# A change to a kernel

A Trainium2 kernel in Tile. Each change is traced through the code before it is run; then its result is given, and at the end why.

## The inputs

The reference program's inputs, by name, type and shape:

~~~text
x: float32 [16, 256, 256]
itok_B_0_6: int32 [16]
L0_cond_down_w: float32 [8, 256, 128]
L0_cond_down_b: float32 [8, 128]
L0_cond_up_w: float32 [8, 128, 256]
L0_cond_up_b: float32 [8, 256]
L0_cond_ln_g: float32 [8, 256]
L0_cond_ln_b: float32 [8, 256]
L0_ffn_gate_w: float32 [256, 8]
L0_ffn_gate_b: float32 [8]
L0_ffn_sh_w1: float32 [256, 1024]
L0_ffn_sh_b1: float32 [1024]
L0_ffn_sh_w2: float32 [1024, 256]
L0_ffn_sh_b2: float32 [256]
L0_ffn_ew1: float32 [8, 256, 1024]
L0_ffn_eb1: float32 [8, 1024]
L0_ffn_ew2: float32 [8, 1024, 256]
L0_ffn_eb2: float32 [8, 256]
~~~

## The kernel

This version passes the check below. Parts that the changes do not touch are left out, as marked.

~~~python
from contextlib import ExitStack, nullcontext
import concourse.bass as bass
import concourse.tile as tile
from concourse import mybir
from concourse.bass import ds
from concourse.masks import make_identity
from concourse._compat import with_exitstack
F32 = mybir.dt.float32
F16 = mybir.dt.float16
I32 = mybir.dt.int32
AF = mybir.ActivationFunctionType
ALU = mybir.AluOpType
AX = mybir.AxisListType
PSUM = bass.MemoryType.PSUM
DRAM = bass.MemoryType.DRAM
P = 128
NB = 16
S = 256
D = 256
FF = 1024
E = 8
NT = NB * S
NTILE = NT // P
NC = FF // P
KC = D // P
BLK = 256
NSTAT = 2
NFULL = 32 - NSTAT * E
STREAM = (0, (NFULL + 2) // 3, (NFULL + 2) // 3 + (NFULL + 1) // 3)
NHALF = 24
SURE = 5
TOP_AT = 18
# ... lines 33 to 39 stand in the diff
TG = 1024
P0_AT = 3
RATIO = 1.2
N_ACT = 10
N_TAB = 3
TINY = 75
N_AHEAD = 16
ALT = (3, 5, 7)
# ... lines 48 to 50 left out
POOLED = tuple(range(0, NB, 2))
# ... lines 52 to 56 left out
WCOLS = O_W2 + 2 * NC * D
TAILF = 11 + D
EXP_MASK = 0x7F800000
S_BITS = float((127 + 14 + 127) << 23)
R_BITS = float(14 << 23)
ROOT_S_BITS = float(204 << 23)
ROOT_R_BITS = float(50 << 23)
LN_EPS = 1e-5
RSQRT_SEED = float(0x5F3759DF)
@with_exitstack
def adapter_moe_kernel(
    ctx: ExitStack,
    tc: tile.TileContext,
    x: bass.AP,
    xT: bass.AP,
    ids: bass.AP,
    adp: bass.AP,
    rows: bass.AP,
    lngb: bass.AP,
    gate_w: bass.AP,
    gate_b: bass.AP,
    ew: bass.AP,
    eb2: bass.AP,
    sb2: bass.AP,
    out: bass.AP,
):
    nc = tc.nc
    keep = ctx.enter_context(tc.tile_pool(name="keep", bufs=1))
    hp = ctx.enter_context(tc.tile_pool(name="hp", bufs=2))
    dp = ctx.enter_context(tc.tile_pool(name="dp", bufs=1, space=DRAM))
    ps_a = ctx.enter_context(tc.tile_pool(name="ps_a", bufs=3, space=PSUM))
    ps_y = ctx.enter_context(tc.tile_pool(name="ps_y", bufs=1, space=PSUM))
    early = ctx.enter_context(ExitStack())
# ... lines 90 to 98 stand in the diff
    xlnT = const([P, NB, 2, KC, S], F16, "xlnT")
    wsh = const([P, WCOLS], F16, "wsh")
    tsh = const([P, 11], F32, "tsh")
    L = const([P, NTILE, E], F32, "L")
    oh = const([P, 2, NTILE, E], F32, "oh")
    m1 = const([P, NTILE], F32, "m1")
    sli = const([P, 2, NTILE], I32, "sli")
    tst = [const([P, TAILF], F32, f"tst{i}") for i in range(NBUF)]
    ident = const([P, P], F16, "ident")
    make_identity(nc, ident)
    def pow2_scales(m, s_bits, r_bits):
        n = m.shape[1]
        e = hp.tile([P, n], I32, tag=f"p2e{n}", name=f"p2e{n}")
        nc.vector.tensor_scalar(m, m, 1e-18, None, ALU.max)
        nc.vector.tensor_scalar(e, m.bitcast(I32), EXP_MASK, None, ALU.bitwise_and)
        nc.vector.tensor_scalar(s_bits.bitcast(I32), e, -1.0, S_BITS, ALU.mult, ALU.add)
        nc.vector.tensor_scalar(r_bits.bitcast(I32), e, R_BITS, None, ALU.subtract)
    def pow2_root_ops(v, s_bits, r_bits):
        n = v.shape[1]
        e = hp.tile([P, n], I32, tag=f"p2e{n}", name=f"p2e{n}")
        V = nc.vector
        return (
            lambda: V.tensor_scalar(v, v, 1e-36, None, ALU.max),
            lambda: V.tensor_scalar(
                e, v.bitcast(I32), 24, 23, ALU.logical_shift_right, ALU.logical_shift_left
            ),
            lambda: V.tensor_scalar(
                s_bits.bitcast(I32), e, -1.0, ROOT_S_BITS, ALU.mult, ALU.add
            ),
            lambda: V.tensor_scalar(r_bits.bitcast(I32), e, ROOT_R_BITS, None, ALU.add),
        )
    def pow2_root_scales(v, s_bits, r_bits):
        for f in pow2_root_ops(v, s_bits, r_bits):
            f()
    def allmax(dst, src):
        nc.gpsimd.partition_all_reduce(dst, src, P, bass.bass_isa.ReduceOp.max)
# ... lines 135 to 141 stand in the diff
    hbound = const([P, 1], F32, "hbound")
    mx = const([P, 2], F32, "mx")
    sx = const([P, 2], F32, "sx")
    rx = const([P, 2], F32, "rx")
    rlog = const([P, 1], F32, "rlog")
    gw = const([P, 2, KC, E], F16, "gw")
    def x_scales():
        nc.vector.tensor_reduce(amx0[:, 0:1], gb_t[:, 0:16], AX.X, ALU.max, apply_absolute_value=True)
        nc.vector.tensor_reduce(amx0[:, 1:2], gb_t[:, 16:32], AX.X, ALU.max, apply_absolute_value=True)
        nc.vector.tensor_reduce(amx0[:, 2:3], gw32, AX.XY, ALU.max, apply_absolute_value=True)
        allmax(amx, amx0)
        nc.vector.tensor_tensor(hbound, amx[:, 0:1], amx[:, 1:2], ALU.add)
        nc.vector.scalar_tensor_tensor(
            hbound, hbound, 2.0 * 256.0 * 256.0, hbound, ALU.mult, ALU.mult
        )
        nc.vector.tensor_scalar(mx[:, 0:1], amx[:, 0:1], 16.0, amx[:, 1:2], ALU.mult, ALU.add)
        nc.vector.tensor_copy(mx[:, 1:2], amx[:, 2:3])
        pow2_scales(mx, sx, rx)
        nc.vector.tensor_tensor(rlog, rx[:, 0:1], rx[:, 1:2], ALU.mult)
        nc.vector.tensor_scalar(gw[:, 0], gw32, sx[:, 1:2], None, ALU.mult)
        nc.vector.scalar_tensor_tensor(
            gw[:, 1], gw32, sx[:, 1:2], gw[:, 0], ALU.mult, ALU.subtract
        )
    pooled = []
    def anchor(ins):
        pooled[:] = [getattr(ins, "ins", ins)]
    def rsqrt(pool, r, var, n):
        V = nc.vector
        t = pool.tile([P, n], F32, tag=f"rs_t{n}", name="rs_t")
        a = pool.tile([P, n], F32, tag=f"rs_a{n}", name="rs_a")
        V.tensor_scalar(a, var, LN_EPS, None, ALU.add)
        yield
        V.tensor_scalar(
            r.bitcast(I32), a.bitcast(I32), -0.5, RSQRT_SEED, ALU.mult, ALU.add
        )
        yield
        for _ in range(3):
            V.scalar_tensor_tensor(t, r, -0.5, r, ALU.mult, ALU.mult)
            yield
            V.tensor_tensor(t, t, a, ALU.mult)
            yield
            V.scalar_tensor_tensor(r, t, 1.5, r, ALU.add, ALU.mult)
# ... lines 184 to 187 left out
    pyt = [ps_y.tile([P, 2, D], F32, tag=f"py{t}", name=f"py{t}") for t in range(2)]
# ... lines 189 to 191 left out
    def halves(w):
        return w[:, O_W1 : O_W1 + 2 * KC * FF], w[:, O_W2 : O_W2 + 2 * NC * D]
    def mlp_steps(xin, w, tail, evac, nt=2, act_hi=False, hh=None):
        n_tok = nt * P
        if hh is None:
            hh = hp.tile([P, 2, NC, BLK], F16, tag="hh", name="hh")
# ... lines 198 to 200 left out
        def g1(c):
# ... lines 202 to 215 left out
            nc.scalar.activation(
# ... lines 217 to 220 left out
                scale=tail[:, 8:9],
            )
            if c % 4 == 3:
                hi = hh[:, 0, c - 3 : c + 1, 0:n_tok]
                h4 = h32[:, :, 0:n_tok]
                if act_hi:
                    nc.scalar.activation(hi, h4, AF.Copy, scale=tail[:, 9:10])
                else:
                    nc.vector.tensor_scalar(hi, h4, tail[:, 9:10], None, ALU.mult)
                later.append(
                    lambda: nc.vector.scalar_tensor_tensor(
                        hh[:, 1, c - 3 : c + 1, 0:n_tok], h4, tail[:, 9:10], hi,
                        ALU.mult, ALU.subtract,
                    )
                )
        def g2(c):
# ... lines 237 to 240 left out
            q, t = c // 2 // nt * 2 + c % 2, c // 2 % nt
            seq = [
                (hl, wl, k)
                for k in range(q * 2, q * 2 + 2)
                for hl, wl in ((0, 0), (0, 1), (1, 0))
            ]
            for i, (hl, wl, k) in enumerate(seq):
                mm = nc.tensor.matmul(
                    py[t],
                    hh[:, hl, k, t * P : (t + 1) * P],
# ... lines 251 to 254 left out
                last_mm[:] = [getattr(mm, "ins", mm)]
            if q == 3 and c % 2:
                later.append(lambda: evac(t, py[t]))
        return g1, g2, nt
    pend = []
    last_mm = []
    later = []
    def settle(n):
        ins = None
        for f in later[:n]:
            ins = f()
            ins = getattr(ins, "ins", ins)
        del later[:n]
        return ins
    def unit_steps(unit):
        g1, g2, nt = unit
        prev, pn = pend.pop() if pend else (None, 0)
        pend.append((g2, nt))
# ... lines 273 to 284 left out
    def flush():
        g2, nt = pend.pop()
        settle(9)
        for c in range(4 * nt):
            g2(c)
        settle(9)
    def shared_unit(b, act_hi=False):
        def evac(t, py):
            dst = base[:, 2 * b + t, :]
            nc.vector.scalar_tensor_tensor(dst, py, tsh[:, 10:11], dst, ALU.mult, ALU.add)
        return mlp_steps(xlnT[:, b], halves(wsh), tsh, evac, act_hi=act_hi)
# ... lines 296 to 298 left out
    junk = [xlnT[:, NB - 2 : NB].rearrange("p b l k s -> p (b l k s)")]
    def alloc_wst(pool):
        i = len(wst)
        wst.append(pool.tile([P, WCOLS], F16, tag=f"wst{i}", name=f"wst{i}", bufs=1))
    def prep_half(e, h):
        n = 2056 - 8 * h
        if e in ALT:
            o = h * 2 * 2056
            t = xlnT.rearrange("p b l k s -> p (b l k s)")[:, o : o + 2 * n].bitcast(F32)
        else:
            t = wp.tile([P, 2056], F32, tag="wf", name="wf", bufs=2)
# ... lines 310 to 313 left out
    class Prep:
# ... lines 315 to 326 left out
        def bmax(self):
            nc.vector.tensor_reduce(
                self.m0[:, 1:2], self.wf[0][:, 2048:2056], AX.X, ALU.max,
# ... lines 330 to 333 left out
        def hscale_step(self, i):
            m = self.m
            if i == 0:
                nc.vector.scalar_tensor_tensor(
                    m[:, 1:2], m[:, 1:2], 2.0, m[:, 1:2], ALU.mult, ALU.mult
                )
            else:
                nc.vector.scalar_tensor_tensor(
                    m[:, 1:2], m[:, 0:1], hbound, m[:, 1:2], ALU.mult, ALU.add
# ... lines 343 to 350 left out
        def tail1(self, tl):
            nc.vector.tensor_copy(tl[:, 0:8], self.wf[0][:, 2048:2056])
            nc.vector.tensor_tensor(tl[:, 8:9], rx[:, 0:1], self.rc[:, 0:1], ALU.mult)
            nc.vector.tensor_copy(tl[:, 9:10], self.sc[:, 1:2])
        def tail2(self, tl):
            rc = self.rc
            ins = nc.vector.tensor_tensor(tl[:, 10:11], rc[:, 1:2], rc[:, 2:3], ALU.mult)
            return getattr(ins, "ins", ins)
# ... lines 359 to 373 left out
        def hi(self, h):
            w, o = self.weights(), (O_W1, O_W2)[h]
            n = 2048 // HIP
            for i in range(HIP):
                ins = nc.scalar.activation(
                    w[:, o + i * n : o + (i + 1) * n], self.wf[h][:, i * n : (i + 1) * n],
                    AF.Copy, scale=self.sc[:, 2 * h : 2 * h + 1],
                )
            return getattr(ins, "ins", ins)
        def lo_steps(self, h):
            w, o = self.weights(), (O_W1, O_W2)[h]
            n = 2048 // LOP
            for i in range(LOP):
                ins = nc.vector.scalar_tensor_tensor(
# ... lines 388 to 390 left out
                    ALU.mult, ALU.subtract,
                )
                yield getattr(ins, "ins", ins)
        def lo(self, h):
            return list(self.lo_steps(h))[-1]
        def split_steps(self):
            e, tail = self.e, tst[self.e % NBUF]
            nc.vector.tensor_copy(tail[:, 0:11], self.tl)
            nc.sync.dma_start(tail[:, 11 : 11 + D], eb2[e : e + 1, :].partition_broadcast(P))
# ... lines 400 to 407 left out
    def run(steps):
        for _ in steps:
# ... lines 410 to 414 left out
    def load_xT(ap, b):
        xTt = ap.tile([P, KC, S], F32, tag="xTt", name="xTt", bufs=4)
        nc.sync.dma_start(xTt, xT[b])
        return xTt
    def adapter_load(ap, b, early=None, xTt=None):
        xt = ap.tile([P, 2, D], F32, tag="xt", name="xt", bufs=6)
        nc.sync.dma_start(xt, x[b * S : (b + 1) * S, :].rearrange("(t p) d -> p t d", p=P))
        if xTt is None:
            xTt = load_xT(ap, b)
        if early is not None:
            early()
# ... lines 426 to 442 stand in the diff
                pz, wa[:, k * P : (k + 1) * P], xTt[:, k, :], start=k == 0, stop=k == KC - 1
            )
        zT = ap.tile([P, S], F32, tag="zT", name="zT")
        return zT, lambda: nc.scalar.activation(zT, pz, AF.Relu, bias=wa[:, 512:513])
    def adapter_up(loaded, zT):
        wa = loaded[2]
        py = ps_t.tile([P, 2, D], F32, tag="pt", name="pya")
        for t in range(2):
            nc.tensor.matmul(
                py[:, t, :], zT[:, t * P : (t + 1) * P], wa[:, 256:512], start=True, stop=True
            )
        return py
    def adapter_stats(ap, loads, pys):
        n = len(loads)
        st = ap.tile([P, 2 * n, 6], F32, tag=f"st{n}", name="st")
        mv = ap.tile([P, 2 * n, 2], F32, tag=f"mv{n}", name="mv")
        rstd = ap.tile([P, 2 * n], F32, tag=f"rstd{n}", name="rstd")
        for i in range(n):
            y = loads[i][0]
            nc.vector.tensor_tensor(y, pys[i], y, ALU.add)
            yield 600
            for t in range(2):
                nc.vector.bn_stats(st[:, 2 * i + t, :], y[:, t, :])
                yield 335
        for j in range(2 * n):
            nc.vector.bn_aggr(mv[:, j, :], st[:, j, :])
# ... lines 469 to 502 stand in the diff
        pt = ps_t.tile([P, 2, KC, S], F16, tag="pt", name="ptx")
        for t in range(2):
            for l in range(2):
# ... lines 506 to 512 stand in the diff
        return lambda: nc.scalar.activation(xlnT[:, b], pt, AF.Copy)
    turned = []
    def gate(b):
        pg = ps_t.tile([P, 2, E], F32, tag="pt", name="pg")
        for t in range(2):
            tok = slice(t * P, (t + 1) * P)
            seq = [(xl, wl, k) for k in range(KC) for xl, wl in ((0, 0), (0, 1), (1, 0))]
            for i, (xl, wl, k) in enumerate(seq):
                nc.tensor.matmul(
                    pg[:, t, :], xlnT[:, b, xl, k, tok], gw[:, wl, k, :],
                    start=i == 0, stop=i == len(seq) - 1,
                )
        return lambda: nc.vector.scalar_tensor_tensor(
            L[:, 2 * b : 2 * b + 2, :], pg, rlog,
            gateb_b.unsqueeze(1).broadcast_to([P, 2, E]), ALU.mult, ALU.add,
        )
    room = base[:, NTILE - 1, :].bitcast(I32)
    scratch = []
    def iota_f(n, name, base=0, step=1, cm=0, dt=F32):
        if dt is I32:
            ti = const([P, n], I32, name)
        else:
            o = sum(scratch)
            ti = room[:, o : o + n]
            scratch.append(n)
        nc.gpsimd.iota(ti, pattern=[[step, n]], base=base, channel_multiplier=cm)
        if dt is I32:
            return ti
        tf = const([P, n], dt, name)
# ... lines 542 to 551 stand in the diff
    nc.vector.memset(ones, 1.0)
    mc = const([P, len(GRPS) + 1, E], F16, "mc")
    nc.vector.memset(mc[:, 0, :], 0.0)
    def route_top(rp, g):
        V = nc.vector
        j0, GRP = G0[g], GRPS[g]
        TJ = [P, GRP, E]
        js = slice(j0, j0 + GRP)
        rev_b = rev8.unsqueeze(1).broadcast_to(TJ)
        def rt(shape, dt, name):
            return rp.tile(shape, dt, tag=name, name=name)
        def first_max(src, m, o):
            i = rt([P, GRP], F32, "imax")
            t = rt(TJ, F32, "fm")
            V.tensor_reduce(m, src, AX.X, ALU.max)
            yield
            V.tensor_tensor(t, src, m.unsqueeze(2).broadcast_to(TJ), ALU.is_ge)
            yield
            V.tensor_tensor(t, t, rev_b, ALU.mult)
            yield
            V.tensor_reduce(i, t, AX.X, ALU.max)
            yield
            V.tensor_tensor(o, rev_b, i.unsqueeze(2).broadcast_to(TJ), ALU.is_equal)
# ... lines 575 to 577 left out
        L2 = rt(TJ, F32, "L2")
        V.scalar_tensor_tensor(L2, oh[:, 0, js, :], -3.0e38, Lg, ALU.mult, ALU.add)
        yield
        m2 = rt([P, GRP], F32, "m2")
        yield from first_max(L2, m2, oh[:, 1, js, :])
        M = rt(TJ, F16, "M")
        V.tensor_tensor(M, oh[:, 0, js, :], oh[:, 1, js, :], ALU.add)
        yield
        ms = rt([P, E], F32, "ms")
        V.tensor_reduce(ms, M.rearrange("p j e -> p e j"), AX.X, ALU.add)
        yield
        V.tensor_tensor(mc[:, g + 1, :], mc[:, g, :], ms, ALU.add)
# ... lines 590 to 598 left out
    def route_slots(rp, g, M):
        V = nc.vector
        j0, GRP = G0[g], GRPS[g]
        TJ = [P, GRP, E]
        js = slice(j0, j0 + GRP)
        def rt(shape, dt, name):
            return rp.tile(shape, dt, tag=name, name=name)
        pr = ps_t.tile(TJ, F32, tag="pt", name="pr")
        nc.tensor.matmul(pr, ltri, M, start=True, stop=False)
        for j in range(GRP - 1):
            n = GRP - 1 - j
            nc.tensor.matmul(
                pr[:, j + 1 :, :], ones, M[:, j : j + 1, :].broadcast_to([P, n, E]),
                start=False, stop=False,
            )
        nc.tensor.matmul(
            pr, ones, mc[:, g : g + 1, :].broadcast_to(TJ), start=False, stop=True
        )
        slot = rt(TJ, F32, "slot")
        V.tensor_tensor(slot, pr, vbase.unsqueeze(1).broadcast_to(TJ), ALU.add)
        yield
        t2 = rt([P, 2, GRP, E], F32, "t2")
        V.tensor_tensor(
            t2, oh[:, :, js, :], slot.unsqueeze(1).broadcast_to([P, 2, GRP, E]), ALU.mult
        )
        yield
        sl = rt([P, 2, GRP], F32, "sl")
        V.tensor_reduce(sl, t2, AX.X, ALU.add)
        yield
# ... lines 628 to 643 stand in the diff
    def apart(group, ins):
        ins = getattr(ins, "ins", ins)
        tc.declare_no_dep(ins, group=group, reason="rows of the scatters differ")
        tc.add_to_no_dep_group(group, ins)
# ... lines 648 to 657 stand in the diff
    stat = const([P, 3], I32, "stat")
# ... lines 659 to 673 stand in the diff
    ident32 = const([P, P], F32, "ident32")
    nc.vector.tensor_copy(ident32, ident)
    counted = []
    def block_table(rp, ahead):
        V = nc.vector
        def rt(shape, dt, name):
            return rp.tile(shape, dt, tag=name, name=name)
        pc = ps_t.tile([P, E], F32, tag="pt", name="pc")
        mm = nc.tensor.matmul(pc, ones, mc[:, len(GRPS), :], start=True, stop=True)
        counted.append(getattr(mm, "ins", mm))
# ... lines 684 to 689 stand in the diff
        V.tensor_scalar(ni[:, 1, :], rest, 1, None, ALU.bitwise_and)
        V.tensor_tensor(ni[:, 0, :], rest, ni[:, 1, :], ALU.subtract)
        n = rt([P, 2, E], F32, "n")
        V.tensor_copy(n, ni)
        rb = rt([P, 2, E], F32, "rb")
        V.tensor_copy(rb[:, 0, :], rbase[:, 0, :])
        V.tensor_tensor(rb[:, 1, :], rbase[:, 1, :], rest, ALU.add)
        ea = rt([P, 2, E], F32, "ea")
        eb = rt([P, 2, E], F32, "eb")
        V.tensor_copy(ea, n)
        ends, dst = ea, eb
        for sh in (1, 2, 4):
            V.tensor_copy(dst[:, :, 0:sh], ends[:, :, 0:sh])
            V.tensor_tensor(dst[:, :, sh:], ends[:, :, sh:], ends[:, :, : E - sh], ALU.add)
            ends, dst = dst, ends
        odd0 = rt([P, 1], F32, "odd0")
        V.tensor_scalar(odd0, ends[:, 0, E - 1 : E], float(2 * NFULL), None, ALU.max)
        V.tensor_scalar(ends[:, 1, :], ends[:, 1, :], odd0, None, ALU.add)
        starts = rt([P, 2, E], F32, "starts")
        V.tensor_tensor(starts, ends, n, ALU.subtract)
# ... lines 710 to 742 stand in the diff
        )
        prev = rt([1, NFULL], I32, "prev")
        V.tensor_copy(prev[:, 1:], metaf[:, 0, 0 : NFULL - 1])
        for r, i in enumerate(STREAM):
            V.memset(prev[:, i : i + 1], E - 3 + r)
        V.tensor_tensor(metaf[:, 1, :], metaf[:, 0, :], prev, ALU.not_equal)
        V.tensor_scalar(metah, ei[:, POS_H:NPOS], E - 1, None, ALU.min)
        V.tensor_copy(used, ends[:, 1, E - 1 : E])
    w1t = const([P, NTILE], F32, "w1t")
    w2t = const([P, NTILE], F32, "w2t")
    def top2_weights(rp):
        V = nc.vector
        T8 = [P, NTILE, E]
        def rt(shape, name):
            return rp.tile(shape, F32, tag=name, name=name, bufs=1)
        tmp = rt(T8, "tmp")
        ex = rt(T8, "ex")
        V.tensor_tensor(tmp, L, m1.unsqueeze(2).broadcast_to(T8), ALU.subtract)
        nc.scalar.activation(ex, tmp, AF.Exp)
        rs = rt([P, NTILE], "rs")
        V.tensor_reduce(rs, ex, AX.X, ALU.add)
        V.reciprocal(rs, rs)
        pv = rt([P, 2, NTILE], "pv")
        for c in range(2):
            V.tensor_tensor(tmp, ex, oh[:, c], ALU.mult)
            V.tensor_reduce(pv[:, c, :], tmp, AX.X, ALU.add)
            V.tensor_tensor(pv[:, c, :], pv[:, c, :], rs, ALU.mult)
        den = rt([P, NTILE], "den")
        V.tensor_tensor(den, pv[:, 0, :], pv[:, 1, :], ALU.add)
        V.tensor_scalar(den, den, 1e-9, None, ALU.add)
        V.reciprocal(den, den)
        V.tensor_tensor(w1t, pv[:, 0, :], den, ALU.mult)
        V.tensor_tensor(w2t, pv[:, 1, :], den, ALU.mult)
    alloc_wst(keep)
# ... lines 777 to 784 stand in the diff
                    yield False
                yield True
        fillers = shared_steps()
        clock = {"pe": 0.0, "dve": 0.0, "tiny": 75.0}
        delayed = []
        def at(k, f):
            delayed.append([k, f])
# ... lines 792 to 796 left out
        def substep():
# ... lines 798 to 800 left out
            scatter_ids(SCAT)
# ... lines 802 to 810 left out
        def pe(ns, k=0):
            clock["pe"] += ns
            for _ in range(k):
                substep()
        def merge(*gens):
            res = [[] for _ in gens]
# ... lines 817 to 832 left out
        ld, hl, ys = {}, {}, {}
        with tc.manual_schedule(engines=ALLE | {ET.Pool}):
            nc.scalar.activation(warm, half, AF.Gelu_apprx_tanh)
            pw = ps_a.tile([P, BLK], F32, tag="pa", name="pw")
            for _ in range(N_WARM):
                nc.tensor.matmul(pw, ones, ones.unsqueeze(1).broadcast_to([P, 2, P]), start=True, stop=True)
            nc.sync.dma_start(ids_sb, ids)
            def first():
                nc.sync.dma_start(gb_t, lngb)
                nc.sync.dma_start(gw32, gate_w)
                xTs.append(load_xT(ap, 1))
            xTs = []
            ld[0] = adapter_load(ap, 0, first)
            wf = [prep_half(E, 0)]
            ld[1] = adapter_load(ap, 1, xTt=xTs[0])
            ld[2] = adapter_load(ap, 2)
# ... lines 849 to 855 stand in the diff
                f()
                return adapter_up(ld[b], z)
            def now(gen):
                return [v for v in gen if not (v is None or isinstance(v, int))]
            adapter_x(ap, ld[0])
            py = up(0)
            ps = Prep(E, wf)
# ... lines 863 to 866 left out
            def few(n):
                for _ in range(n):
# ... lines 869 to 882 left out
            hl[0] = adapter_hi(ap, 0)
            adapter_lo(0, hl[0])
            los = ps.lo_steps(0)
            next(los)
            copied = adapter_T(0, hl[0])()
            hi1 = getattr(copied, "ins", copied)
# ... lines 889 to 891 left out
        with (
            tc.manual_schedule(engines={ET.SP, ET.DVE, ET.Pool, ET.Activation}),
            tc.issue_after(hi1), tc.issue_after(turned[0]),
        ):
# ... lines 896 to 912 left out
            hl[1] = adapter_hi(ap, 1)
# ... lines 914 to 917 left out
            adapter_lo(1, hl[1])
# ... lines 919 to 927 left out
        with tc.manual_schedule(engines={ET.SP}):
            NP = NB // 2
            lev, pys, preps = [], first_py, None
            def rest(n):
                for _ in range(n):
# ... lines 933 to 947 left out
            def norm(bs, n):
                yield from rest(n)
                for i, b in enumerate(bs):
                    for j, ns in enumerate(adapter_ln(b, ys[b])):
                        yield ns
                        if i and j == 1:
                            hl[bs[0]] = adapter_hi(ap, bs[0])
                adapter_lo(bs[0], hl[bs[0]])
                yield 663
                hl[bs[1]] = adapter_hi(ap, bs[1])
                yield from rest(3)
                adapter_lo(bs[1], hl[bs[1]])
                yield 663
            def prep_calls():
                for _ in range(3):
# ... lines 963 to 965 left out
            def step(p):
# ... lines 967 to 975 left out
                if p == 1:
                    at(1, adapter_T(1, hl[1]))
# ... lines 978 to 1000 left out
                if p - 1 < NP:
                    ds_ = []
                    if p > 1:
                        for b in (2 * p - 2, 2 * p - 1):
                            ds_.append(at(1, adapter_T(b, hl[b])))
# ... lines 1006 to 1014 left out
            with tc.issue_after(last[0]), tc.issue_after(pooled[0]), tc.issue_after(hi1), tc.issue_after(turned[0]):
                for p in range(1, 4):
                    step(p)
            for p in range(4, NP + 3):
                step(p)
            while delayed:
                substep()
# ... lines 1022 to 1037 stand in the diff
        store_split(0)
        block_table(rp, ahead)
        nxt = Prep(2, prep_load(2))
        store_split(1)
        run(nxt.steps())
        store_split(2)
# ... lines 1044 to 1050 stand in the diff
        return dict(nt=2, pos=POS_F + 2 * i, ring=(E + d) % NBUF, meta=i)
    NS = NSTAT * E
    for s in range(NS):
        units.append(dict(nt=2, pos=2 * s, ring=s // NSTAT % NBUF, meta=None))
    for d in range(NFULL):
        units.append(full_unit(d))
        if d in HALF_AT:
            j = HALF_AT.index(d)
            units.append(dict(nt=1, pos=POS_H + j, ring=None, meta=j))
    NU = len(units)
    at_h = [s for s, u in enumerate(units) if u["nt"] == 1]
# ... lines 1062 to 1080 stand in the diff
        if u["nt"] == 2:
            e = nc.sync.value_load(metaf[0:1, 0, j : j + 1], min_val=0, max_val=E - 1)
            chg = nc.sync.value_load(metaf[0:1, 1, j : j + 1], min_val=0, max_val=1)
            kw = dict(cond=chg, cond_hint=False)
            u["w"], u["tail"] = halves(wst[u["ring"]]), tst[u["ring"]]
        else:
            e = nc.sync.value_load(metah[0:1, j : j + 1], min_val=0, max_val=E - 1)
            u["w"] = [
                wp.tile([P, 2056], F32, tag="wf", name="wf", bufs=2)[:, 0:2048].bitcast(F16)
                for _ in range(2)
            ]
            u["tail"] = cp.tile([P, TAILF], F32, tag="tsth", name="tsth", bufs=1)
        src = scr[ds(e, 1)].rearrange("o p f -> (o p) f")
# ... lines 1094 to 1107 stand in the diff
            ysb = cp.tile([P, D], F32, tag="ysb", name="ysb", bufs=4)
            with tc.issue_after(scaled[0]) if static else nullcontext():
                ins = nc.vector.scalar_tensor_tensor(
# ... lines 1111 to 1130 stand in the diff
            settle(9)
        for c in range(4):
            g2(c)
        settle(9)
    def combine_load(g):
        if g < NBUF:
# ... lines 1137 to 1147 stand in the diff
        j0 = 2 * b % (TG // P)
# ... lines 1149 to 1155 stand in the diff
                    nc.vector.scalar_tensor_tensor(
                        base[:, j, :], y, w[:, j : j + 1], base[:, j, :], ALU.mult, ALU.add
# ... lines 1158 to 1164 stand in the diff
            base[:, 2 * b : 2 * b + 2, :],
        )
    def add_x(b):
        xr = xlnT[:, 2 + b % 2].rearrange("p l k s -> p (l k s)").bitcast(F32)
        xr = xr.rearrange("p (t d) -> p t d", t=2)
        nc.sync.dma_start(xr, x[b * S : (b + 1) * S, :].rearrange("(t p) d -> p t d", p=P))
        bb = base[:, 2 * b : 2 * b + 2, :]
        nc.gpsimd.tensor_tensor(bb, bb, xr, ALU.add)
        nc.gpsimd.tensor_tensor(bb, bb, sb2_b.unsqueeze(1).broadcast_to([P, 2, D]), ALU.add)
    early.close()
    ps_c = ctx.enter_context(tc.tile_pool(name="ps_c", bufs=1, space=PSUM))
# ... lines 1176 to 1183 stand in the diff
            u["w"], u["tail"] = halves(wst[u["ring"]]), tst[u["ring"]]
# ... lines 1185 to 1192 stand in the diff
            if s < NS:
                e, r = s // NSTAT + 2, s % NSTAT
                if 2 < e < E:
                    if r == 0:
                        if e + 1 < E:
                            wf = prep_load(e + 1)
                        run(nxt.split_steps())
                        store_split(e)
                    elif e + 1 < E:
                        nxt = Prep(e + 1, wf)
                        run(nxt.scale_steps())
            if NS <= s + 2 < NU and units[s + 2]["nt"] == 2:
                block_weights(units[s + 2])
            if s in HLOAD:
                block_weights(HLOAD[s])
            if s == TOP_AT:
# ... lines 1209 to 1216 stand in the diff
            for j in range(SURE, SURE + 2):
                extra_half(j)
            with tc.If(count > 2 * NFULL + SURE + 2):
                for j in range(SURE + 2, NHALF):
                    extra_half(j)
        whole_unit()
        yl = {g: combine_load(g) for g in range(NT // TG)}
        for _ in fillers:
            pass
        for b in range(NB - 1):
            combine(b, yl[b * S // TG])
            store(b)
        combine(NB - 1, yl[NT // TG - 1])
        flush()
        store(NB - 1)
def _layout(i):
# ... lines 1233 to 1237 left out
    adp = np.concatenate([wd, a[pre + "up_w"], a[pre + "down_b"][:, :, None]], axis=2)
    rows = np.concatenate([a[pre + "up_b"], a[pre + "ln_g"], a[pre + "ln_b"]], axis=1)
    lngb = np.concatenate(
        [a[pre + "ln_g"].reshape(P, 16), a[pre + "ln_b"].reshape(P, 16)], axis=1
# ... lines 1242 to 1246 left out
    ew = np.concatenate(
        [
            w1.reshape(n, KC, P, NC, P).transpose(0, 2, 3, 1, 4).reshape(n, P, KC * FF),
            b1.reshape(n, NC, P).transpose(0, 2, 1),
            w2.reshape(n, NC, P, D).transpose(0, 2, 1, 3).reshape(n, P, NC * D),
        ],
        axis=2,
    )
    return {
        "x": x.reshape(NT, D),
        "xT": x.reshape(NB, S, KC, P).transpose(0, 3, 2, 1),
        "ids": a["itok_B_0_6"].reshape(1, NB),
        "adp": adp,
        "rows": rows,
# ... lines 1261 to 1265 left out
        "sb2": a[ffn + "sh_b2"].reshape(1, D),
    }
def kernel(**inputs):
# ... lines 1269 to 1283 left out
    args.append(nc.dram_tensor("out_0_dram", (NT, D), F32, kind="ExternalOutput").ap())
# ... lines 1285 to 1287 left out
    return r.results[0]["out_0_dram"].reshape(NB, S, D)
~~~

## The check

Each version is built for the chip and then run in the instruction-level simulator with its race detector on. The run must end, and the outputs must be finite and agree with the reference within bounds. A version can fail by a data race, a semaphore race, a deadlock, NaN or inf, wrong values, a read of memory that it has not written, or a refusal by the build. The simulator fills memory that was never written with NaN and refuses most reads of bytes that still belong to an earlier tile. Tile gives a tile its slot at its first write; tiles of one tag take their slots in the order in which the code first writes them, while other ready work may be reordered; a deadlock over slots is found when the kernel is built.

## Change 1, to the kernel above

~~~diff
--- before.py
+++ after.py
@@ -33,7 +33,11 @@
 POS_F = 2 * NSTAT * E
 POS_H = POS_F + 2 * NFULL
 NPOS = POS_H + NHALF
-NV = E * NT + (NPOS - POS_F) * P
+ESH = 6
+EBLK = 1 << ESH
+NULLB = E * EBLK
+NV = (NULLB + 1) * P
+PW = 544
 NBUF = 3
 GRPS = (4, 4, 4, 4, 4, 4, 4, 4)
 G0 = tuple(sum(GRPS[:g]) for g in range(len(GRPS) + 1))
@@ -90,9 +94,8 @@
     ps_t = early.enter_context(tc.tile_pool(name="ps_t", bufs=3, space=PSUM))
     scr = dp.tile([E, P, WCOLS], F16, tag="scr", name="scr")
     scrt = dp.tile([E, P, TAILF], F32, tag="scrt", name="scrt")
-    xrow = dp.tile([NT, 2 * D], F16, tag="xrow", name="xrow")
-    idx = dp.tile([NV, 1], I32, tag="idx", name="idx")
-    yrow = dp.tile([2 * NT + NV, D], F32, tag="yrow", name="yrow")
+    xslot = dp.tile([NV, PW], F16, tag="xslot", name="xslot")
+    yrow = dp.tile([2 * NT, D], F32, tag="yrow", name="yrow")
     def const(shape, dt, name):
         return keep.tile(shape, dt, tag=name, name=name)
     base = const([P, NTILE, D], F32, "base")
@@ -135,7 +138,6 @@
     ids_sb = const([1, NB], I32, "ids_sb")
     gw32 = const([P, KC, E], F32, "gw32")
     gb_t = const([P, 32], F32, "gb_t")
-    sb2_b = const([P, D], F32, "sb2_b")
     gateb_b = const([P, E], F32, "gateb_b")
     amx0 = const([P, 3], F32, "amx0")
     amx = const([P, 3], F32, "amx")
@@ -426,17 +428,20 @@
         pid = nc.sync.value_load(ids_sb[0:1, b : b + 1], min_val=0, max_val=7)
         wa = ap.tile([P, 513], F32, tag="wa", name="wa", bufs=4)
         nc.sync.dma_start(wa, adp[ds(pid, 1)].rearrange("o p f -> (o p) f"))
-        rw = ap.tile([P, 3, D], F32, tag="rw", name="rw", bufs=6)
+        ub = ap.tile([P, 1, D], F32, tag="ub", name="ub", bufs=2)
+        row = rows[ds(pid, 1), :]
+        nc.sync.dma_start(ub[:, 0, :], row[:, 0:D].partition_broadcast(P))
+        rw = ap.tile([P, 2, D], F32, tag="rw", name="rw", bufs=6)
         nc.sync.dma_start(
-            rw.rearrange("p r d -> p (r d)"), rows[ds(pid, 1), :].partition_broadcast(P)
+            rw.rearrange("p r d -> p (r d)"), row[:, D : 3 * D].partition_broadcast(P)
         )
-        return xt, xTt, wa, rw
+        return xt, xTt, wa, rw, ub
     def adapter_x(ap, loaded):
-        y, xTt, wa, rw = loaded
-        anchor(nc.gpsimd.tensor_tensor(y, y, rw[:, 0:1, :].broadcast_to([P, 2, D]), ALU.add))
+        y, xTt, wa, rw, ub = loaded
+        anchor(nc.gpsimd.tensor_tensor(y, y, ub.broadcast_to([P, 2, D]), ALU.add))
         return y, xTt, wa, rw
     def adapter_z(ap, loaded):
-        y, xTt, wa, rw = loaded
+        y, xTt, wa, rw = loaded[:4]
         pz = ps_t.tile([P, S], F32, tag="pt", name="pz")
         for k in range(KC):
             nc.tensor.matmul(
@@ -469,34 +474,37 @@
             yield
         yield from rsqrt(ap, rstd, mv[:, :, 1], 2 * n)
         for i in range(n):
-            y, xTt, wa, rw = loads[i]
+            y, xTt, wa, rw = loads[i][:4]
             yield (rw, y, mv[:, 2 * i : 2 * i + 2, :], rstd[:, 2 * i : 2 * i + 2])
     def adapter_ln(b, st):
         rw, y, mv, rstd = st
         xn = base[:, 2 * b : 2 * b + 2, :]
         for t in range(2):
             nc.vector.scalar_tensor_tensor(
-                y[:, t, :], y[:, t, :], mv[:, t, 0:1], rw[:, 1, :], ALU.subtract, ALU.mult
+                y[:, t, :], y[:, t, :], mv[:, t, 0:1], rw[:, 0, :], ALU.subtract, ALU.mult
             )
             yield 396
         for t in range(2):
             nc.vector.scalar_tensor_tensor(
-                xn[:, t, :], y[:, t, :], rstd[:, t : t + 1], rw[:, 2, :], ALU.mult, ALU.add
+                xn[:, t, :], y[:, t, :], rstd[:, t : t + 1], rw[:, 1, :], ALU.mult, ALU.add
             )
             yield 396
+    pay = {}
+    def payload(ap, b):
+        g = b // 2
+        if g not in pay:
+            scatter_ids(sum(j // 4 <= g - 3 for _, j in todo))
+            pay[g] = ap.tile([P, 4, PW], F16, tag="pay", name="pay", bufs=3)
+        return pay[g][:, 2 * (b % 2) : 2 * (b % 2) + 2, :]
     def adapter_hi(ap, b):
-        hl = ap.tile([P, 2, 2, D], F16, tag="hl", name="hl")
+        hl = payload(ap, b)
         xn = base[:, 2 * b : 2 * b + 2, :]
-        nc.scalar.activation(hl[:, :, 0, :], xn, AF.Copy, scale=sx[:, 0:1])
+        nc.scalar.activation(hl[:, :, 0:D], xn, AF.Copy, scale=sx[:, 0:1])
         return hl
     def adapter_lo(b, hl):
         xn = base[:, 2 * b : 2 * b + 2, :]
         ins = nc.vector.scalar_tensor_tensor(
-            hl[:, :, 1, :], xn, sx[:, 0:1], hl[:, :, 0, :], ALU.mult, ALU.subtract
-        )
-        nc.sync.dma_start(
-            xrow[b * S : (b + 1) * S, :].rearrange("(t p) f -> p t f", p=P),
-            hl.rearrange("p t l d -> p t (l d)"),
+            hl[:, :, D : 2 * D], xn, sx[:, 0:1], hl[:, :, 0:D], ALU.mult, ALU.subtract
         )
         return getattr(ins, "ins", ins)
     def adapter_T(b, hl):
@@ -506,7 +514,7 @@
                 for k in range(KC):
                     ins = nc.tensor.transpose(
                         pt[:, l, k, t * P : (t + 1) * P],
-                        hl[:, t, l, k * P : (k + 1) * P],
+                        hl[:, t, l * D + k * P : l * D + (k + 1) * P],
                         ident,
                     )
         turned[:] = [getattr(ins, "ins", ins)]
@@ -542,10 +550,10 @@
         nc.vector.tensor_copy(tf, ti)
         return tf
     rev8 = iota_f(E, "rev8", base=E, step=-1)
-    vbase = iota_f(E, "vbase", step=NT)
+    vbase = iota_f(E, "vbase", step=EBLK * P)
     iota128 = iota_f(P, "iota128", dt=F16)
     iota_p = iota_f(1, "iota_p", cm=1)
-    tokid = iota_f(2 * NTILE, "tokid", step=P, cm=1, dt=I32)
+    padbase = iota_f(E, "padbase", step=EBLK * P, cm=1)
     ltri = const([P, P], F16, "ltri")
     nc.vector.tensor_scalar(ltri, iota128, iota_p, None, ALU.is_gt)
     ones = const([P, P], F16, "ones")
@@ -628,16 +636,24 @@
         ins = V.tensor_copy(sli[:, :, js], sl)
         routed[:] = [getattr(ins, "ins", ins)]
         yield
-        todo.extend((c, j) for j in range(j0, j0 + GRP) for c in range(2))
+        todo.extend((c, j) for c in range(2) for j in range(j0, j0 + GRP))
     todo = []
     def scatter_ids(n):
         for _ in range(min(n, len(todo))):
             c, j = todo.pop(0)
+            rows = pay[j // 4]
             with tc.issue_after(pooled[0]):
+                if j % 4 == 0:
+                    nc.gpsimd.iota(
+                        rows[:, :, 2 * D : PW].bitcast(I32),
+                        pattern=[[2 * P, 4], [0, (PW - 2 * D) // 2]],
+                        base=2 * P * j + c,
+                        channel_multiplier=2,
+                    )
                 ins = nc.gpsimd.indirect_dma_start(
-                    out=idx[:, :],
+                    out=xslot[:, :],
                     out_offset=bass.IndirectOffsetOnAxis(ap=sli[:, c, j : j + 1], axis=0),
-                    in_=tokid[:, c * NTILE + j : c * NTILE + j + 1],
+                    in_=rows[:, j % 4, :],
                     in_offset=None,
                 )
             apart("isc", ins)
@@ -648,10 +664,8 @@
     metaf = const([1, 2, NFULL], I32, "metaf")
     metah = const([1, NHALF], I32, "metah")
     used = const([P, 1], I32, "used")
-    itab = const([P, NPOS], I32, "itab")
-    gtab = const([P, NPOS], I32, "gtab")
-    NTH = NT // P
-    PAD = E * NTH
+    rowt = const([1, NPOS], I32, "rowt")
+    PAD = NULLB
     pos = const([P, 1], F32, "pos")
     nc.vector.tensor_scalar(pos, iota_p, float(POS_F), None, ALU.subtract)
     urow = const([P, 1], F32, "urow")
@@ -659,15 +673,20 @@
     statf = const([P, 3], F32, "statf")
     nc.gpsimd.iota(stat[:, 0:1], pattern=[[1, 1]], base=0, channel_multiplier=1)
     nc.vector.tensor_scalar(
-        stat[:, 1:2], stat[:, 0:1], NSTAT, 5, ALU.logical_shift_right, ALU.logical_shift_left
+        stat[:, 1:2], stat[:, 0:1], NSTAT, ESH, ALU.logical_shift_right, ALU.logical_shift_left
     )
     nc.vector.tensor_scalar(stat[:, 2:3], stat[:, 0:1], 2 * NSTAT - 1, None, ALU.bitwise_and)
     nc.vector.tensor_copy(statf, stat)
     nc.vector.tensor_tensor(urow, statf[:, 1:2], statf[:, 2:3], ALU.add)
+    statk = const([P, 1], F32, "statk")
+    nc.vector.tensor_copy(statk, statf[:, 2:3])
+    mine = const([P, E], F32, "mine")
+    nc.vector.tensor_scalar(mine, vbase, 1.0 / P, statf[:, 1:2], ALU.mult, ALU.is_equal)
     dynp = const([P, 1], F32, "dynp")
     nc.vector.tensor_scalar(dynp, pos, 0.0, None, ALU.is_ge)
     nc.vector.tensor_scalar(statf[:, 0:1], pos, float(PAD), urow, ALU.add, ALU.subtract)
     nc.vector.scalar_tensor_tensor(urow, statf[:, 0:1], dynp, urow, ALU.mult, ALU.add)
+    nc.vector.tensor_scalar(mine, mine, float(2 * NULLB), None, ALU.mult)
     rbase = const([P, 2, E], F32, "rbase")
     nc.vector.tensor_scalar(rbase[:, 0, :], vbase, 1.0 / P, float(2 * NSTAT - PAD), ALU.mult, ALU.add)
     nc.vector.tensor_scalar(rbase[:, 1, :], vbase, 1.0 / P, float(2 * NSTAT - 1 - PAD), ALU.mult, ALU.add)
@@ -684,6 +703,22 @@
         nh = rt([P, E], I32, "nh")
         V.tensor_scalar(nh, pc, float(P - 1), None, ALU.add)
         V.tensor_scalar(nh, nh, 7, None, ALU.logical_shift_right)
+        nhf = rt([P, E], F32, "nhf")
+        V.tensor_copy(nhf, nh)
+        none = rt([P, 1], F32, "none")
+        V.scalar_tensor_tensor(nhf, nhf, statk, mine, ALU.is_le, ALU.mult)
+        V.tensor_reduce(none, nhf, AX.X, ALU.add)
+        V.tensor_tensor(none, none, urow, ALU.add)
+        padi = rt([P, E], I32, "padi")
+        V.tensor_tensor(padi, pc, padbase, ALU.add)
+        for e in range(E):
+            ins = nc.gpsimd.indirect_dma_start(
+                out=xslot[:, :],
+                out_offset=bass.IndirectOffsetOnAxis(ap=padi[:, e : e + 1], axis=0),
+                in_=padrow,
+                in_offset=None,
+            )
+            apart("isc", ins)
         rest = rt([P, E], I32, "rest")
         V.tensor_scalar(rest, nh, 2 * NSTAT, 0, ALU.subtract, ALU.max)
         ni = rt([P, 2, E], I32, "ni")
@@ -710,33 +745,19 @@
         V.tensor_tensor(rb, rb, starts, ALU.subtract)
         sel = rt([P, 2, E], F32, "sel")
         row = rt([P, 1], F32, "row")
-        rowi = rt([P, 1], I32, "rowi")
         V.scalar_tensor_tensor(sel, starts, pos, rb, ALU.is_le, ALU.mult)
         V.scalar_tensor_tensor(rb, ends, pos, sel, ALU.is_gt, ALU.mult)
         V.tensor_reduce(row, rb, AX.XY, ALU.add)
-        V.tensor_scalar(row, row, urow, float(NV // P - 1), ALU.add, ALU.min)
-        V.tensor_copy(rowi, row)
-        itT = rt([P, P], I32, "itT")
-        nc.gpsimd.indirect_dma_start(
-            out=itT[0:NPOS, :],
-            out_offset=None,
-            in_=idx.rearrange("(r c) o -> r (c o)", c=P),
-            in_offset=bass.IndirectOffsetOnAxis(ap=rowi[0:NPOS, 0:1], axis=0),
-        )
-        itf = rt([P, P], F32, "itf")
-        V.tensor_copy(itf[0:NPOS, :], itT[0:NPOS, :])
+        V.tensor_scalar(row, row, none, float(NULLB), ALU.add, ALU.min)
         with tc.issue_after(counted[0]):
             ahead()
-        pi = ps_t.tile([P, P], F32, tag="pt", name="pi")
         pr = ps_t.tile([1, P], F32, tag="pt", name="prow")
         with tc.issue_after(last_mm[0]):
-            nc.tensor.transpose(pi[:, 0:NPOS], itf[0:NPOS, :], ident32[0:NPOS, 0:NPOS])
             nc.tensor.transpose(pr, row, ident32)
-        V.tensor_copy(itab, pi[:, 0:NPOS])
-        V.tensor_scalar(gtab, itab, NT - 1, None, ALU.bitwise_and)
         ei = rt([1, P], I32, "ei")
         V.tensor_copy(ei, pr)
-        V.tensor_scalar(ei, ei, 5, None, ALU.logical_shift_right)
+        V.tensor_copy(rowt, ei[:, 0:NPOS])
+        V.tensor_scalar(ei, ei, ESH, None, ALU.logical_shift_right)
         V.tensor_scalar(
             metaf[:, 0, :], ei[:, POS_F:POS_H].rearrange("o (i c) -> o i c", c=2)[:, :, 0],
             E - 1, None, ALU.min,
@@ -777,8 +798,6 @@
     wp = ctx.enter_context(tc.tile_pool(name="wp", bufs=2))
     rp = ctx.enter_context(tc.tile_pool(name="rp", bufs=1))
     with tc.tile_pool(name="ap", bufs=2) as ap:
-        fill = xlnT[:, NB - 3].rearrange("p l k s -> p (l k s)").bitcast(I32)[:, 0 : NV // P]
-        nc.gpsimd.iota(fill, pattern=[[1, NV // P]], base=2 * NT, channel_multiplier=NV // P)
         def shared_steps():
             for b in range(NB):
                 for _ in unit_steps(shared_unit(b, act_hi=b < N_ACT or b >= ACT_T)):
@@ -849,7 +868,6 @@
             wf.append(prep_half(E, 1))
             nc.sync.dma_start(gateb_b, gate_b.partition_broadcast(P))
             ld[3] = adapter_load(ap, 3)
-            nc.sync.dma_start(idx.rearrange("(p c) o -> p (c o)", p=P), fill)
             x_scales()
             def up(b):
                 z, f = adapter_z(ap, ld[b])
@@ -1022,16 +1040,24 @@
             if preps is not None:
                 run(preps)
             scatter_ids(99)
-            nc.sync.dma_start(sb2_b, sb2.partition_broadcast(P))
     cp = ctx.enter_context(tc.tile_pool(name="cp", bufs=3))
     alloc_wst(cp)
     alloc_wst(cp)
+    sb2_b = cp.tile([P, D], F32, tag="sb2_b", name="sb2_b", bufs=1)
+    padrow = cp.tile([P, PW], F16, tag="padrow", name="padrow", bufs=1)
     hhx = cp.tile([P, 2, NC, P], F16, tag="hhx", name="hhx", bufs=1)
     junk[0] = hhx.rearrange("p l c s -> p (l c s)")
     def ahead():
         for _ in range(N_AHEAD):
             next(fillers)
     with tc.manual_schedule(engines={ET.SP}):
+        nc.gpsimd.memset(padrow[:, 0 : 2 * D], 0.0)
+        nc.gpsimd.iota(
+            padrow[:, 2 * D : PW].bitcast(I32), pattern=[[0, (PW - 2 * D) // 2]],
+            base=2 * NT, channel_multiplier=1,
+        )
+        nc.sync.dma_start(xslot[NULLB * P : NV, :], padrow)
+        nc.sync.dma_start(sb2_b, sb2.partition_broadcast(P))
         wf = prep_load(1)
         with tc.issue_after(routed[0]):
             run(Prep(1, wf).steps())
@@ -1044,7 +1070,6 @@
     with tc.issue_after(counted[0]):
         for _ in range(N_TAB):
             whole_unit()
-    last_gather = []
     units = []
     def full_unit(d):
         i = STREAM[d % 3] + d // 3
@@ -1062,19 +1087,6 @@
     HLOAD = {
         max(NS - 2, (at_h[i - 1] if i else 0) + 2): units[h] for i, h in enumerate(at_h)
     }
-    def block_gather(u):
-        nt = u["nt"]
-        xg = cp.tile([P, 2, 2 * D], F16, tag="xg", name="xg", bufs=3)
-        for t in range(nt):
-            q = u["pos"] + t
-            ins = nc.gpsimd.indirect_dma_start(
-                out=xg[:, t, :],
-                out_offset=None,
-                in_=xrow[:, :],
-                in_offset=bass.IndirectOffsetOnAxis(ap=gtab[:, q : q + 1], axis=0),
-            )
-        last_gather[:] = [getattr(ins, "ins", ins)]
-        u["xg"] = xg
     def block_weights(u):
         j = u["meta"]
         kw = {}
@@ -1094,14 +1106,21 @@
         nc.sync.dma_start(u["tail"], scrt[ds(e, 1)].rearrange("o p f -> (o p) f"), **kw)
         for w, lo in zip(u["w"], (O_W1, O_W2)):
             nc.sync.dma_start(w, src[:, lo : lo + 4096], **kw)
-    def block_T(u):
+    blocks = xslot.rearrange("(r c) f -> r c f", c=P)
+    def block_T(u, idtag="idt"):
         xgT = cp.tile([P, 2, KC, BLK], F16, tag="xgT", name="xgT", bufs=3)
+        ids = cp.tile([P, 2, 2], F16, tag=idtag, name=idtag, bufs=4 if idtag == "idt" else 2)
         for t in range(u["nt"]):
+            q = u["pos"] + t
+            r = nc.sync.value_load(rowt[0:1, q : q + 1], min_val=0, max_val=NULLB)
+            src = blocks[ds(r, 1)].rearrange("o c f -> (o c) f")
             nc.sync.dma_start_transpose(
                 out=xgT[:, :, :, t * P : (t + 1) * P].rearrange("p l k s -> p (l k) s"),
-                in_=u["xg"][:, t, :],
+                in_=src[:, 0 : 2 * D],
             )
+            nc.sync.dma_start(ids[:, t, :], src[:, 2 * D : 2 * D + 2])
         u["xgT"] = xgT
+        u["ids"] = ids
     def block_unit(u, hh=None):
         nt, tail, static = u["nt"], u["tail"], u["meta"] is None
         def evac(t, py):
@@ -1111,20 +1130,20 @@
                     ysb, py, tail[:, 10:11], tail[:, 11 : 11 + D], ALU.mult, ALU.add
                 )
             evacuated[:] = [getattr(ins, "ins", ins)]
-            q = u["pos"] + t
             ins = nc.gpsimd.indirect_dma_start(
                 out=yrow[:, :],
-                out_offset=bass.IndirectOffsetOnAxis(ap=itab[:, q : q + 1], axis=0),
+                out_offset=bass.IndirectOffsetOnAxis(ap=u["ids"][:, t, :].bitcast(I32), axis=0),
                 in_=ysb,
                 in_offset=None,
+                bounds_check=2 * NT - 1,
+                oob_is_err=False,
             )
             apart("ysc", ins)
         return mlp_steps(u["xgT"], u["w"], tail, evac, nt, hh=hh)
     def extra_half(j):
         u = dict(nt=1, pos=POS_H + j, ring=None, meta=j)
-        block_gather(u)
         block_weights(u)
-        block_T(u)
+        block_T(u, "idh")
         g1, g2, _ = block_unit(u, hhx)
         for c in range(NC):
             g1(c)
@@ -1137,11 +1156,12 @@
             yl = wst[g]
         else:
             yl = xlnT[:, 0:8].rearrange("p b l k s -> p (b l k s)")
-        yl = yl.bitcast(F32).rearrange("p (c j d) -> p c j d", c=2, d=D)
-        for c in range(2):
-            r0 = c * NT + g * TG
+        yl = yl.bitcast(F32).rearrange("p (j c d) -> p j c d", c=2, d=D)
+        for h in range(2):
+            r0 = 2 * (g * TG + h * TG // 2)
             nc.sync.dma_start(
-                yl[:, c], yrow[r0 : r0 + TG, :].rearrange("(j p) d -> p j d", p=P)
+                yl[:, 4 * h : 4 * h + 4].rearrange("p j c d -> p j (c d)"),
+                yrow[r0 : r0 + TG, :].rearrange("(j p c) d -> p j (c d)", p=P, c=2),
             )
         return yl
     def combine(b, yl):
@@ -1149,7 +1169,7 @@
         for t in range(2):
             j = 2 * b + t
             for c, w in ((0, w1t), (1, w2t)):
-                y = yl[:, c, j0 + t, :]
+                y = yl[:, j0 + t, c, :]
                 if c == 1 and b in POOLED:
                     nc.scalar.activation(y, y, AF.Copy, scale=w[:, j : j + 1])
                 else:
@@ -1158,7 +1178,7 @@
                     )
         if b in POOLED:
             bb = base[:, 2 * b : 2 * b + 2, :]
-            nc.gpsimd.tensor_tensor(bb, bb, yl[:, 1, j0 : j0 + 2, :], ALU.add)
+            nc.gpsimd.tensor_tensor(bb, bb, yl[:, j0 : j0 + 2, 1, :], ALU.add)
     def store(b):
         nc.sync.dma_start(
             out[b * S : (b + 1) * S, :].rearrange("(t p) d -> p t d", p=P),
@@ -1176,8 +1196,6 @@
     spots[:] = [(ps_a, "pa")] * 3 + [(ps_c, "pc")]
     py2[1] = [ps_c.tile([P, D], F32, tag=f"pz{t}", name=f"pz{t}") for t in range(2)]
     with tc.manual_schedule(engines={ET.SP}):
-        for u in units[:3]:
-            block_gather(u)
         nxt = Prep(3, prep_load(3))
         run(nxt.scale_steps())
         for u in units[:NS]:
@@ -1185,8 +1203,6 @@
         block_T(units[0])
         block_T(units[1])
         for s, u in enumerate(units):
-            if s + 3 < NU:
-                block_gather(units[s + 3])
             for n, _ in enumerate(unit_steps(block_unit(u))):
                 if n == 6 and s + 2 < NU:
                     block_T(units[s + 2])
@@ -1209,8 +1225,7 @@
                 with tc.issue_after(evacuated[0]):
                     top2_weights(cp)
             if TOP_AT < s <= TOP_AT + NB:
-                with tc.issue_after(last_gather[0]):
-                    add_x(s - TOP_AT - 1)
+                add_x(s - TOP_AT - 1)
         settle(9)
         count = nc.values_load(used[0:1, 0:1], min_val=0, max_val=2 * NFULL + NHALF)
         with tc.If(count > 2 * NFULL + SURE):
~~~

### Trace

1. The hunks, in diff order.
- Constants: `NV=(NULLB+1)*P`, `EBLK=64`, `NULLB=512`, `PW=544`.
- DRAM: `xrow` and `idx` become `xslot [65664,544]`. `yrow` shrinks to 8192 rows.
- `sb2_b` moves from `keep` to `cp`.
- Adapter load: a new tag `ub` (bufs=2), and `rw` drops to two rows. Its readers change indices.
- `hl` becomes a slice of `pay` (tag `pay`, bufs=3). The `xrow` store goes.
- `vbase` step is 8192. `padbase` replaces `tokid`.
- `todo` order changes, and the scatter sends whole rows with ids written by an iota.
- `rowt`, `statk` and `mine` replace `itab` and `gtab`. The table gains `none` and eight pad scatters, and loses the `idx` gather.
- The `fill` iota and its store go. `padrow` and a null-block store come.
- `block_gather` goes. `block_T` transposes from DRAM and loads ids.
- The evac scatter uses a bounds check. The combine layout changes, and `add_x` loses `issue_after`.

2. Slot numbers. `slot = pr + vbase` gives expert e rows from 8192e. An expert takes at most 4096 tokens, because the two choices differ, so tokens end by 8192e+4095. Pads sit at `pc + padbase`, reaching at most 8192e+4096+127=8192e+4223, which is below the next expert. The null block is rows 65536 to 65663, and NV is 65664. All values are exact in F32, and the index tiles are I32.

3. Is a block ever read whose rows nobody wrote? With 130 tokens, `nh=(130+127)>>7=2`, the pads cover rows 130 to 257, and block 1 (rows 128 to 255) is full. For static position p, `statk=p&3`, and `mine` is 1024 where `e*64 == (p>>2)<<6`. With nh=2 and k=2, `is_le` holds, `none=1024+urow`, and the `min` gives 512, the null block. With nh=0, k=0 is null too. For p at or above 32, p>>2 is at least 8, so `mine` is 0. A dynamic position inside a segment gets 64e+4+pos-starts. Outside any segment it gets pos+512, clamped to 512. Unwritten blocks are never selected.

4. `mine` is compared before it is scaled. `statf[:, 0:1]` is overwritten between, but only column 1 is read, and `statk` was copied from column 2 earlier. `urow` at the table is the final one. Expert number: `ei >> 6` gives e, and 512>>6=8 is clamped to 7. `rowt` is copied before that in-place shift, so it holds block numbers.

5. Payload ids. The iota writes `[P,4,16]` I32 at byte 1024 of each 1088-byte row, with values 2*(128j+p)+c. `todo` is c=0 for four j, then c=1, so the iota runs at j%4==0 once per c. Does the c=1 iota overwrite ids that c=0 scatters are still reading? The iota is not in group `isc`, only the scatters are, so the write-after-read dependence on `rows` stays and the Tile semaphores hold it.

6. `pay` lifetime. At pair g, tile g takes the slot of g-3, and `scatter_ids(sum(j // 4 <= g - 3 ...))` first issues what remains of that group. At g=0 to 2 the count is zero. At g=3 it drains group 0, provided `route_slots` has already extended `todo`. The loop runs to p=NP+2, and `norm` starts with `rest`. The merge lines are left out, so the exact order is unprinted. If the extend came later in code, the scatter would still depend on routing and not on tile g, but this remains a risk.

7. `ub` with two slots. Loads 0, 1, 2 and 3 are coded before `adapter_x(ap, ld[0])`, and SP and Pool are in manual order. Does SP block on ub2 for ever? ub2 needs the Pool add of block 0, which reads xt0 and ub0, both ahead of ub2 on SP. Ahead of that add on Pool stands `allmax(amx, amx0)`, fed by `gb_t` and `gw32`, loaded in `first()` inside load 0. So Pool advances and ub2 gets its slot. ub3 needs the add of block 1, which reads xt1 and ub1, already issued. The second prep half sits between ub2 and ub3, so a prep maximum ahead of that add is fed too. The place of the block-1 add is in omitted lines. On what is printed there is no cycle, given order per engine.

8. Tuple shapes. `adapter_load` returns five items. `adapter_x` unpacks five and returns four, `adapter_z` and `adapter_stats` cut to four, and `loaded[2]` is still `wa`. `rw` rows 0 and 1 are now gain and bias, matching the new readers.

9. Pad row. `padrow` gets zeros on columns 0 to 511 and ids 8192+p, on Pool, before the SP store and the pad scatters. The store overlaps `xslot[:, :]`, so it is ordered against earlier scatters and the later pads. Pads join `isc`, but their rows are disjoint from token rows (step 2). `padi` reads one PSUM operand on VectorE, which is legal; GpSimd reads no PSUM here.

10. `block_T`. `rowt` is complete before the `value_load`. The transpose reads 128x512 F16 from DRAM into SBUF, issued from SP. The Trainium skill (DMA page) allows a transpose on HWDGE only, with 2-byte dtype and an SBUF destination. All transposes are on SP, so its warning about two transposing streams is not met. The block reads follow every `isc` writer through the tracked dependence on `xslot`. The id load moves four bytes per partition, and its bitcast gives `[P,1]` I32.

11. `idt` has four slots. While unit s runs, its n==6 call needs a slot for s+2, with s-1, s and s+1 live. Unit s-2's last evac is appended at c=7 during unit s-1's steps and settled at their end. The settle lines are left out, but six steps precede the request. `idh` has two slots and is used one unit at a time, with `settle(9)` at the end.

12. Output. Real ids 0 to 8191 each occur once, so `yrow` is fully written. Pad ids from 8192 up are dropped by `bounds_check=2 * NT - 1`. Combine for g, h reads 1024 rows as `(j p c)`, with j=4, p=128, c=2, and row 2*token+c lands at `yl[:, j, c, :]`, as the new readers index it.

13. Space. `ap` gains 3*4352-4096=8960 for `pay` and 2048 for `ub`, and loses 6144 on `rw`, so about 4.9 KB net. `keep` loses well over 1 KB. `cp` loses 6144 and gains about 2.2 KB. The total cannot be formed. `add_x` without its issue order keeps its data dependences on `base`, `xr` and `sb2_b`, the last loaded earlier on SP.

14. Weighing: no certain fault appears. The riskiest access is the reuse of a `pay` slot, whose remaining scatters the drain in `payload` issues first. Next is `ub`, closed by the block-0 add depending only on earlier loads. The leftover risk is a slot deadlock in omitted order. A pass is the forecast.

Verdict before the run: it passes the check (chance of passing: 66 in 100).

### Result

The version passed the check.

## Why change 1 passed

A near version failed with a data race:

~~~text
RaceCondition: Single-core race (core 0)
WRITE(yrow_75) without proper synchronization with prior op WRITE(yrow_75) that updates DMASW5_49 to 224, but this WRITE only waited on DMASW5_49 >= 208. Both are SDMA packets (numbered per (queue, engine) ring, over the whole run, in the order their producers registered them): prior is packet #109 on SWDGE queue 0 (qPoolDynamic) engine 1; current is packet #110 on SWDGE queue 0 (qPoolDynamic) engine 8: different SDMA engines of one queue, and nothing but a waited semaphore orders packets across engines. Remedy: wait the earlier DMA's semaphore before issuing the later one, or keep every packe [cut]
[cut]
~~~

From that version to this one:

~~~diff
--- before.py
+++ after.py
@@ -96,5 +96,5 @@
     scrt = dp.tile([E, P, TAILF], F32, tag="scrt", name="scrt")
     xslot = dp.tile([NV, PW], F16, tag="xslot", name="xslot")
-    yrow = dp.tile([2 * NT + (E + 1) * P, D], F32, tag="yrow", name="yrow")
+    yrow = dp.tile([2 * NT, D], F32, tag="yrow", name="yrow")
     def const(shape, dt, name):
         return keep.tile(shape, dt, tag=name, name=name)
@@ -1136,4 +1136,6 @@
                 in_=ysb,
                 in_offset=None,
+                bounds_check=2 * NT - 1,
+                oob_is_err=False,
             )
             apart("ysc", ins)
~~~

The weak place is the evac scatter in `block_unit`. Each one writes `yrow[:, :]` at data-dependent rows, and `apart("ysc", ins)` declares no dependence among them, so Tile puts no wait on account of `yrow` between two of them. That holds only while no two name the same row.

Real ids are `2*(128j+p)+c`, so each of the 8192 occurs once. Pad ids do repeat: one `padrow` with `base=2 * NT, channel_multiplier=1` fills every expert's tail and the null block, so each padded or null block carries ids from 8192 up, at most to 8319, again. The lines `bounds_check=2 * NT - 1, oob_is_err=False` drop those rows, so no pad row reaches `yrow`.

The near version had neither line and gave `yrow` `(E + 1) * P` more rows, so pads were written. Its message reports two unordered writes of `yrow_75`: the later waited for 208 where the earlier raises `DMASW5_49` to 224, one DMA's 16, with packets on engines 1 and 8. The likely pair is two blocks' scatters hitting one pad row. The rule comes from the message, and the Trainium skill's DMA page agrees that nothing orders DMAs across engines.

The earlier kernel kept pads apart with `fill`, which gave every slot its own dump row. How the chip drops such rows is not run.

The trace in hindsight. The forecast was right. Step 12 decided it, with unique real ids and pads "dropped by `bounds_check=2 * NT - 1`". It did not say that pad ids repeat between blocks while `ysc` removes their order, and step 14 ranked `pay` and `ub` above this place.

Step 11's "six steps precede the request" counts the yields before the seventh, where `n == 6` falls; the work done by then is in left-out lines.

Step 3 is false in that a dynamic position inside a segment "gets 64e+4+pos-starts": that is the full-block segment only, and the odd half gets `64e+3+rest+pos-starts`.

Steps 6, 7 and 11 rested on left-out lines; the pass settles their doubts over slot deadlock, and step 13's over space.

To carry over. When scatters are declared free of mutual dependence, check that no destination row is named by two of them, padding rows included, or that a bounds check drops the repeats.
